# A change to a kernel

A Trainium2 kernel in raw Bass. Each change is traced through the code before it is run; then its result is given, and at the end why.

## The inputs

From the reference program:

~~~python
kernel_name = 'mk_adaln_attn_ffn_d1_seqx_r4_ac83b5'
~~~

The reference program's inputs, by name, type and shape:

~~~text
x: float32 [2, 1024, 256]
cond_8: float32 [2, 8]
L0_cond_W_base: float32 [256, 256]
L0_cond_b_base: float32 [256]
L0_cond_As: float32 [8, 16, 256]
L0_cond_Bs: float32 [8, 256, 16]
L0_attn_in_proj_w: float32 [1024, 256]
L0_attn_out_proj_w: float32 [256, 512]
L0_attn_conv_w_f: float32 [512, 4]
L0_attn_conv_b_f: float32 [512]
L0_attn_x_proj_w_f: float32 [48, 512]
L0_attn_dt_proj_w_f: float32 [512, 16]
L0_attn_dt_proj_b_f: float32 [512]
L0_attn_A_log_f: float32 [512, 16]
L0_attn_D_f: float32 [512]
L0_attn_conv_w_r: float32 [512, 4]
L0_attn_conv_b_r: float32 [512]
L0_attn_x_proj_w_r: float32 [48, 512]
L0_attn_dt_proj_w_r: float32 [512, 16]
L0_attn_dt_proj_b_r: float32 [512]
L0_attn_A_log_r: float32 [512, 16]
L0_attn_D_r: float32 [512]
L0_cond2_weight: float32 [8, 256, 256]
L0_cond2_mask: float32 [256, 256]
L0_cond2_bias: float32 [256]
L0_ffn_Wg: float32 [256, 8]
L0_ffn_bg: float32 [8]
L0_ffn_W1: float32 [8, 256, 1024]
L0_ffn_W2: float32 [8, 1024, 256]
L0_ffn_W3: float32 [8, 256, 1024]
~~~

## The kernel

This version passes the check below. Parts that the changes do not touch are left out, as marked.

~~~python
from contextlib import ExitStack
import numpy as np
import concourse.bass as bass
from concourse import mybir
F = mybir.dt.float32
I32 = mybir.dt.int32
U32 = mybir.dt.uint32
ALU = mybir.AluOpType
ACT = mybir.ActivationFunctionType
AX = mybir.AxisListType
NB, T, C = 2, 1024, 256
DI, NS, RK, KC = 512, 16, 16, 4
XD = RK + 2 * NS
E, H = 8, 1024
NTT = NB * T // 128
NT = (2 * NB * T + E * 127) // 128
PAD = KC - 1
NQ, NA = 2 * NB, 2 * NTT
TPB = T // 128
SL, TH = 64, T // 2
NU = NQ * SL
OWN_EVERY, OWN_AT = 4, 3
NR, ND, NH, NP, KD, LAG, EV, NW = 3, 3, 3, 3, 6, 2, 4, 3
def at(q, s):
# ... lines 25 to 32 stand in the diff
CONV_AT = {9 + 2 * m_: (0, m_, 1) for m_ in range(4)}
CONV_AT |= {i: (q_, g // 2, g % 2) for q_, slots in CONV_SLOTS.items() for g, i in enumerate(slots)}
XD_AT = {19: (0, 1), 50: (1, 0), 52: (1, 1), at(1, 38): (2, 0), at(1, 40): (2, 1), at(2, 42): (3, 0), at(2, 44): (3, 1)}
AHEAD = 8
KEEP_AT = {i + AHEAD + 1: q_ for i, (q_, h_) in XD_AT.items() if h_}
X1_AT = {0: (0, 1, 0), 1: (0, 1, 1), 56: (1, 0, 0), 57: (1, 0, 1), 59: (1, 1, 0), 60: (1, 1, 1)}
IN_AT = {5 + m_: (0, m_, 1) for m_ in range(4)}
# ... lines 40 to 57 stand in the diff
    "cf", "tli", "sh", "tl", "tend", "tst", "cmp", "eif", "eid", "bse", "pa0", "pa1", "pa2",
    "pt0", "pos0", "pt1", "pos1", "posi", "lo", "hi", "lof", "hif", "hit", "rhs", "hot0", "hot1", "hot2", "hot3",
    "inv", "tokf", "des0", "des1", "tok", "des"]
RT = {name: k + 1 for k, name in enumerate(ROUTE)}
def build(nc, d, out):
    ctx = ExitStack()
    with ctx:
        def sb(name, shape, dt=F):
            return ctx.enter_context(nc.sbuf_tensor(name, shape, dt))
        def sem(name):
            return ctx.enter_context(nc.semaphore("s_" + name))
# ... lines 69 to 79 left out
        Y = [ctx.enter_context(nc.psum_tensor(f"ps_y{j}", [128, TH], F)) for j in range(2)]
# ... lines 81 to 84 left out
        PS = Y + [DU, U] + DE + P2
        X_dram = nc.dram_tensor("X_scratch", (NB * T, C), F, kind="Internal").ap()
        bc_dram = nc.dram_tensor("bc_scratch", (NB * 2, 2 * NS, T), F, kind="Internal").ap()
        arena = sb("arena", [128, 42 * T + 8 * PAD])
        am = Arena(arena)
        X = [am.view(2, T) for _ in range(NB)]
        xp = am.view(4, T + 2 * PAD)
        xc = [am.view(4, T) for _ in range(2)]
        dt, ya = am.view(KD, TH), am.view(4, T)
        sc1, cdiag = am.view(2, TH), am.view(2, 4, 128)
# ... lines 95 to 100 stand in the diff
        first = Arena(ring.rearrange("p a b n t -> p (a b n t)"))
        asm, bst, bss, wbT = first.view(C), first.view(C), first.view(NB, C), first.view(2, C)
        ident = sb("ident", [128, 128])
        wrep = sb("wrep", [128, NB])
        wmT = sb("wmT", [128, NB, 2, C])
        bb = sb("bb", [128, 2])
        ipT = sb("ipT", [128, 2, 2 * DI])
        opT = sb("opT", [128, 4, C])
        cw = sb("cw", [128, 2, 4, KC])
        cb = sb("cb", [128, 2, 4])
        xpT = sb("xpT", [128, 2, 4, XD])
        dtT = sb("dtT", [RK, 2, DI])
        dtb = sb("dtb", [128, 2, 4])
        Al = sb("Al", [128, 2, 4, NS])
# ... lines 115 to 120 stand in the diff
        hlast = sb("hlast", [128, 4, NS])
        diag = sb("diag", [128, 4, 128])
        mx = sb("mx", [128, NTT, E])
        mi = sb("mi", [128, NTT, E], U32)
        ones_r, bias2, bgr = rows[:, 0:128], rows[:, 128:128 + C], rows[:, 128 + C:128 + C + E]
# ... lines 126 to 128 left out
        HB = [slice(0, 512), slice(512, 1024)]
# ... lines 130 to 146 left out
        eid, tok, dest = (af.view(NT).bitcast(I32) for _ in range(3))
        hot, hit, rhs = af.view(NA, 128), af.view(NA, NT), af.view(NA, 2, NT)
        inv, tokf, desf = af.view(2, NT), af.view(NT), af.view(NT)
        l_w0, l_x0, l_ip, l_w, l_w2c, l_x, l_rc = (sem("l_" + n) for n in ("w0", "x0", "ip", "w", "w2c", "x", "rc"))
        l_late = sem("l_late")
        l_dump, l_bc = sem("l_dump"), sem("l_bc")
        l_ring = [sem(f"l_ring{k}") for k in range(NR)]
        l_st = [sem(f"l_st{k}") for k in range(2 + 4)]
        l_w13 = [sem(f"l_w13_{k}") for k in range(NW)]
# ... lines 156 to 162 stand in the diff
            sem(n) for n in ("bss", "pwm", "wm", "An", "A", "dz", "pad", "gdw"))
        ac_cv0, dv_cv, ac_xc, ac_cd, ac_sp, ac_se, ac_ln, gp_dt = (
            sem(n) for n in ("cv0", "cv", "xc", "cd", "sp", "se", "ln", "dt"))
        ac_dA, dv_du, gp_du, dv_u, gp_u, dv_sA, dv_sB, ac_hl, gp_hc, pe_y = (
            sem(n) for n in ("dA", "du", "gdu", "u", "gu_", "sA", "sB", "hl", "hc", "y"))
# ... lines 168 to 174 stand in the diff
        def whole(t):
            return t[tuple(slice(None) for _ in t.shape)]
        def unit(i):
# ... lines 178 to 185 left out
        def cols_of(q, th):
            return slice(th * TH, th * TH + TH) if q % 2 == 0 else slice(T - th * TH - TH, T - th * TH)
        def nth_sum(q, th, m):
            return 8 * q + 4 * th + m + 1
        def has_x(e, q, m, h):
            if q == 0 and h == 0:
                e.wait_ge(ac_xc, m + 1)
# ... lines 193 to 202 stand in the diff
            e.wait_ge(full[p], k)
            return p
        def is_read(e, name):
            p, k = place[name]
            e.wait_ge(freed[p], k)
        blk = ctx.enter_context(nc.Block())
        @blk.tensor
        def _(e):
            def take(name, banks):
                p = min(banks, key=lambda c: taken[c])
                taken[p] = len(place) + 1
                if turns[p]:
                    e.wait_ge(freed[p], turns[p])
                turns[p] += 1
                place[name] = (p, turns[p])
                return p
            def is_free(name):
                p, k = place[name]
                e.wait_ge(freed[p], k)
            early, both_side = [0, 1, 2, 3, 6, 7], [6, 7]
            def x1(b, h, m, banks):
# ... lines 224 to 229 left out
                t.then_inc(full[p], 1)
            def in_proj(b, m, h, banks):
# ... lines 232 to 237 left out
                t.then_inc(full[p], 1)
            def x_rows(q, h, banks, ks=(0, 1, 2, 3)):
# ... lines 240 to 246 left out
                if ks[-1] == 3:
                    t.then_inc(full[p], 1)
            def conv(q, m, h, ks, banks):
# ... lines 250 to 259 left out
                if ks[-1] == KC - 1:
                    t.then_inc(full[p], 1)
            def step_width(q, th, m, banks):
                is_free(("xd", q, th))
                p = take(("dt", q, th, m), banks)
                e.matmul(PS[p][:, :], dtT[:, q % 2, m * 128:m * 128 + 128], xd[0:RK, HB[th]], start=True,
                         stop=True).then_inc(full[p], 1)
            def second_weight(b, g):
# ... lines 268 to 275 left out
                if g == E - 1:
                    t.then_inc(full[p], 1)
            def gate(b, h, m, banks):
                p = take(("z", b, h, m), banks)
                for k in range(2):
                    t = e.matmul(PS[p][:, :], ipT[:, k, DI + m * 128:DI + m * 128 + 128], X[b][:, k, HB[h]],
                                 start=(k == 0), stop=(k == 1))
                t.then_inc(full[p], 1)
            def out_block(b, h, mo, banks, ks=(0, 1, 2, 3)):
                if ks[0] == 0:
# ... lines 286 to 292 stand in the diff
                    t.then_inc(full[p], 1)
            def tile(b, i, banks):
                cols = slice(i * 128, i * 128 + 128)
                for m in range(2):
                    is_free(("o", b, i // 4, m))
                if (b, i) == (0, 4):
                    is_free(("wb", NB - 1))
                p = take(("x2", b, i), banks)
                for k in range(2):
                    e.matmul(PS[p][:, 0:C], X[b][:, k, cols], wbot[:, b, k, :], start=(k == 0), stop=False)
                e.matmul(PS[p][:, 0:C], ones_r, bias2, start=False, stop=True)
                for k in range(2):
                    t = e.transpose(PS[p][:, C + k * 128:C + k * 128 + 128], X[b][:, k, cols], ident[:, :])
                t.then_inc(full[p], 1)
            def tile_T(b, i, banks):
                sX = tile_buffers(b, i)[1]
                e.wait_ge(ac_X, TILE_NO[b, i] + 1)
                p = take(("XT", b, i), banks)
                for k in range(2):
                    t = e.transpose(PS[p][:, k * 128:k * 128 + 128], sX[:, k * 128:k * 128 + 128], ident[:, :])
                t.then_inc(full[p], 1)
            def tile_lg(b, i):
                sT, p = tile_buffers(b, i)[3], place["XT", b, i][0]
                e.wait_ge(ac_XT, TILE_NO[b, i] + 1)
                for k in range(2):
                    e.matmul(PS[p][:, 0:E], sT[:, k * 128:k * 128 + 128], wg[:, k, :], start=(k == 0), stop=False)
                e.matmul(PS[p][:, 0:E], ones_r, bgr, start=False, stop=True).then_inc(pe_lg, 1)
            def add(i):
                q, th, pr, n = unit(i)
                for j in range(2):
                    m = 2 * pr + j
# ... lines 324 to 330 stand in the diff
                                 stop=False).then_inc(pe_D, 1)
                    if n == 5 + j and q % 2:
                        e.wait_ge(ac_ev, nth_sum(q - 1, 1 - th, m))
                        e.matmul(Y[j][:, :], ident[:, :], ya[:, m, cols_of(q, th)], start=False, stop=False)
# ... lines 335 to 339 left out
                t.then_inc(pe_y, 1)
            e.wait_ge(l_w0, W0)
# ... lines 342 to 348 left out
            e.wait_ge(l_x0, WX)
# ... lines 350 to 356 left out
            e.wait_ge(l_w, W1)
# ... lines 358 to 365 left out
            e.wait_ge(l_late, WL)
            early_turns.extend(turns)
            taken[:] = [0] * 8
            for p in range(2):
                e.wait_ge(freed[p], turns[p])
            def side_work(i):
                side = both_side
# ... lines 373 to 380 left out
                if i in XD_AT:
                    x_rows(*XD_AT[i], side, (0, 1))
                if i - 1 in XD_AT:
                    x_rows(*XD_AT[i - 1], side, (2, 3))
                if i in X1_AT:
                    x1(*X1_AT[i], side)
                if i in IN_AT:
# ... lines 388 to 393 stand in the diff
                    out_block(*OUT_AT[i - 1], side, (2, 3))
                if i in TILE_AT:
                    tile(*TILE_AT[i], side)
                if i - 2 in TILE_AT:
# ... lines 398 to 425 stand in the diff
                             stop=True)
            mf = mm.rearrange("p a e -> p (a e)")
            e.wait_ge(dv_rt, RT["mm"])
# ... lines 429 to 436 stand in the diff
                    e.wait_ge(dv_rt, RT[f"hot{c // 8}"])
                t = e.matmul(PS[4][:, 0:2 * NT], hot[:, c, :], rhs[:, c, :, :].rearrange("p w i -> p (w i)"),
                             start=(c == 0), stop=(c == NA - 1))
            t.then_inc(pe_inv, 1)
            warm(4)
            def tx(i):
# ... lines 443 to 445 left out
                else:
                    e.wait_ge(dv_rt, RT["inv"])
# ... lines 448 to 483 left out
        def _(e):
            def x1(b, h):
                for m in range(2):
# ... lines 487 to 489 left out
                    e.activation(X[b][:, m, HB[h]], PS[p][:, :], ACT.Identity, bias=bb[:, m:m + 1]).then_inc(freed[p], 1)
            def in_proj(b, m, h):
# ... lines 492 to 495 left out
                e.activation(xp[:, m, PAD + h * 512:PAD + h * 512 + 512], PS[p][:, :], ACT.Copy).then_inc(freed[p], 1)
# ... lines 497 to 500 left out
            def first_silu(m):
                e.wait_ge(dv_cv, 3 * (m + 1))
                e.activation(xc[0][:, m, HB[0]], xc[0][:, m, HB[0]], ACT.Silu).then_inc(ac_xc, 1)
# ... lines 504 to 509 left out
            def silu(q, m, h):
# ... lines 511 to 516 left out
                e.activation(xc[q % 2][:, m, HB[1 - h if q % 2 else h]], x, ACT.Silu,
                             bias=cb[:, q % 2, m:m + 1]).then_inc(freed[p], 1)
            def x_rows(q, h):
# ... lines 520 to 524 left out
                e.activation(xd[:, HB[h]], PS[p][0:XD, :], ACT.Copy).then_inc(freed[p], 1)
            def step_width(q, th, m):
# ... lines 527 to 531 left out
                bias = dtb[:, q % 2, m:m + 1]
                e.activation(dt[:, width_at(q, th, m), :], PS[p][:, :], ACT.Relu, bias=bias).then_inc(ac_sp, 1)
                if k >= 2:
                    e.wait_ge(gp_dt, k - 1)
                e.activation(sc1[:, m % 2, :], PS[p][:, :], ACT.Abs, bias=bias).then_inc(freed[p], 1)
            def step_exp(q, th, pr):
                for j in range(2):
                    is_read(e, ("dt", q, th, 2 * pr + j))
                    e.activation(sc1[:, j, :], sc1[:, j, :], ACT.Exp, scale=-1.0).then_inc(ac_se, 1)
            def step_ln(q, th, pr):
                for j in range(2):
                    k = 8 * q + 4 * th + 2 * pr + j
                    e.wait_ge(ac_se, k + 1)
# ... lines 545 to 551 stand in the diff
                    e.wait_ge(gp_dt, 8 * q + 4 * th + 2 * pr + 2)
                if i < 2:
                    is_read(e, ("wb", i))
                for j in (1, 0):
                    m = 2 * pr + j
                    if j and i >= 2:
                        e.wait_ge(dv_sA, i - 1)
# ... lines 559 to 569 left out
            def keep_last(i):
# ... lines 571 to 573 left out
                e.activation(hlast[:, 2 * pr + j:2 * pr + 2, n], hh[:, i % NH, j:2, TH - 1], ACT.Copy).then_inc(ac_hl, 1)
            def evac(i):
                q, th, pr, n = unit(i)
                e.wait_ge(pe_y, i + 1)
                if q == 0 and th == 0:
                    is_full(e, ("wb", NB - 1))
                elif q == 2:
                    for mo in range(2):
                        is_full(e, ("o", 0, 0, mo))
                for j in range(2):
                    e.activation(ya[:, 2 * pr + j, cols_of(q, th)], Y[j][:, ::-1], ACT.Copy).then_inc(ac_ev, 1)
            def tile(b, i):
                st, sX, sB, sT = tile_buffers(b, i)
                p = is_full(e, ("x2", b, i))
                if st < 2 and TILE_NO[b, i] >= 2:
                    e.wait_ge(l_st[st], 32 * (TILE_NO[b, i] // 2))
                e.activation(sX, PS[p][:, 0:C], ACT.Copy).then_inc(ac_X, 1)
            def tile_T(b, i):
                st, sX, sB, sT = tile_buffers(b, i)
                p = is_full(e, ("XT", b, i))
                if st < 2 and TILE_NO[b, i] >= 2:
                    e.wait_ge(pe_lg, TILE_NO[b, i] - 1)
                e.activation(sT, PS[p][:, 0:C], ACT.Copy).then_inc(ac_XT, 1)
            e.wait_ge(l_x0, WX)
            x1(0, 0)
            e.wait_ge(l_w, W1)
# ... lines 600 to 613 left out
                conv_diag(0, m)
            e.wait_ge(dv_An, 1)
            for i in range(NU):
# ... lines 617 to 623 stand in the diff
                        q, th, pr = STEP_AT[i - 2 - w]
                        step_width(q, th, 2 * pr + w)
                if i - 4 in STEP_AT:
# ... lines 627 to 642 left out
                if i - 2 in IN_AT:
                    in_proj(*IN_AT[i - 2])
                if i - 2 in GATE_AT and i - 1 not in GATE_AT:
# ... lines 646 to 664 stand in the diff
                    e.wait_ge(pe_gu, 4 * (i - 2) + 4)
                e.activation(xsT[:, i % 2, :, :].rearrange("p k t -> p (k t)"), PS[4][:, 0:C], ACT.Copy).then_inc(ac_xT, 1)
            def silu_gu(i, c):
# ... lines 668 to 670 left out
                e.activation(sg[:, c, :], PS[c][:, :], ACT.Silu).then_inc(ac_sg, 1)
            def y_out(i):
# ... lines 673 to 675 left out
                e.activation(yo[:, i % 3, :], PS[7][:, 0:C], ACT.Copy).then_inc(ac_yo, 1)
# ... lines 677 to 686 left out
        def _(e):
            def first_conv(m, k):
# ... lines 689 to 693 left out
                e.scalar_tensor_tensor(acc, xp[:, m, k:k + TH], cw[:, 0, m, k:k + 1], acc, ALU.mult,
                                       ALU.add).then_inc(dv_cv, 1)
            def second_weights(b):
                p = is_full(e, ("wb", b))
                e.tensor_tensor(wbot[:, b, :, :].rearrange("p k o -> p (k o)"), X[1][:, 0, 0:512], PS[p][:, :],
                                ALU.mult).then_inc(freed[p], 1)
            def du(i):
# ... lines 701 to 705 left out
                e.tensor_tensor(DU[:, :], dt[:, width_at(q, th, 2 * pr), :], xc[q % 2][:, 2 * pr, HB[th]],
                                ALU.mult).then_inc(dv_du, 1)
            def u(i):
# ... lines 709 to 715 left out
                e.tensor_tensor(U[:, :], DU[:, :], ring[:, turn % NR, 0, i % 2, :], ALU.mult).then_inc(dv_u, 1)
            def scans(i):
# ... lines 718 to 727 left out
                e.tensor_tensor_scan(hh[:, i % NH, 1, :], DE[i % 2][:, :], uA[:, i // 2 % 2, i % 2, :],
                                     hlast[:, 2 * pr + 1, n:n + 1] if th else 0.0, ALU.mult, ALU.add).then_inc(dv_sA, 1)
                e.wait_ge(dv_u, i + 1)
                e.tensor_tensor_scan(U[:, :] if own(i) else hh[:, i % NH, 0, :], dA[:, i % ND, :], U[:, :],
                                     hlast[:, 2 * pr, n:n + 1] if th else 0.0, ALU.mult, ALU.add).then_inc(dv_sB, 1)
            def own_product(i):
# ... lines 734 to 736 left out
                if th == 0:
                    e.tensor_copy(hlast[:, 2 * pr, n:n + 1], U[:, TH - 1:TH]).then_inc(dv_hl, 1)
                if i >= NP:
                    e.wait_ge(pe_y, i - NP + 1)
                e.tensor_tensor(hc[:, i % NP, 0, :], U[:, :], ring[:, turn % NR, 1, i % 2, :], ALU.mult).then_inc(dv_hc, 1)
            def gated(b, h, m):
                p = place["z", b, h, m][0]
# ... lines 744 to 749 stand in the diff
                e.tensor_tensor(X[b][:, mo, HB[h]], PS[p][:, :], X[b][:, mo, HB[h]], ALU.add).then_inc(freed[p], 1)
            def tile(b, i):
                st, sX, sB, sT = tile_buffers(b, i)
                p = place["x2", b, i][0]
                e.wait_ge(ac_X, TILE_NO[b, i] + 1)
                if st < 2 and TILE_NO[b, i] >= 2:
                    e.wait_ge(l_st[st], 32 * (TILE_NO[b, i] // 2))
                e.tensor_tensor(sB, PS[p][:, C:2 * C], sX, ALU.add).then_inc(freed[p], 1)
            def tile_top(b, i):
                tt = b * TPB + i
                p = place["XT", b, i][0]
                e.wait_ge(pe_lg, TILE_NO[b, i] + 1)
                e.max(mx[:, tt, :], PS[p][:, 0:E]).then_inc(dv_mx, 1)
                e.wait_ge(dv_mx, TILE_NO[b, i] + 1)
                e.max_index(mi[:, tt, :], mx[:, tt, :], PS[p][:, 0:E]).then_inc(freed[p], 1)
            def small_work(i):
                if i in YG_AT:
                    gated(*YG_AT[i])
                if i - 2 in OUT_AT:
                    out_block(*OUT_AT[i - 2])
                if i - 2 in TILE_AT:
# ... lines 771 to 776 stand in the diff
            for b in range(NB):
                e.wait_ge(pe_wm, b + 1)
                e.tensor_tensor(wmT[:, b, :, :], PS[b][:, :].rearrange("p (k o) -> p k o", k=2), wbT[:, :, :],
                                ALU.add).then_inc(dv_wm, 1)
            e.wait_ge(ac_A, 1)
            e.tensor_scalar(An[:, :, :, :], An[:, :, :, :], -1.0, None, ALU.mult).then_inc(dv_An, 1)
# ... lines 783 to 787 left out
            for p in range(2, 4):
                if early_turns[p]:
                    e.wait_ge(freed[p], early_turns[p])
            for i in range(NU):
                if i % 16 == 0:
                    du(i)
                u(i)
                scans(i)
# ... lines 796 to 817 stand in the diff
            e.wait_ge(l_rc, 16)
            e.tensor_tensor(oh0, iot, idxf[:, :, 0:1].to_broadcast([128, NTT, E]), ALU.is_equal).then_inc(dv_rt, 1)
            e.tensor_tensor(oh1, iot, idxf[:, :, 1:2].to_broadcast([128, NTT, E]), ALU.is_equal).then_inc(dv_rt, 1)
            after("oh1")
            e.tensor_tensor(mm, oh0, oh1, ALU.add).then_inc(dv_rt, 1)
            e.wait_ge(ac_ex, 1)
            e.tensor_scalar(dn, ed, 1.0, None, ALU.add).then_inc(dv_rt, 1)
# ... lines 825 to 827 left out
            e.tensor_tensor(wt[:, 1, :], ed, wt[:, 0, :], ALU.mult).then_inc(dv_rt, 1)
# ... lines 829 to 831 left out
            for k in range(E):
                e.tensor_tensor_scan(cs[:, :, k], ones[:, 0:NTT], tot[:, :, k], 0.0, ALU.mult, ALU.add).then_inc(dv_rt, 1)
            after(f"cs{E - 1}")
            e.tensor_scalar(cf, cs[:, NTT - 1, :], 127.0, None, ALU.add).then_inc(dv_rt, 1)
# ... lines 836 to 842 left out
            e.tensor_tensor_scan(tend, ones[:, 0:E], tl, 0.0, ALU.mult, ALU.add).then_inc(dv_rt, 1)
# ... lines 844 to 849 left out
            e.tensor_reduce(eif, cmpt, AX.X, ALU.add).then_inc(dv_rt, 1)
            after("eif")
            e.tensor_scalar(eid[:, :], eif, -1.0, None, ALU.add).then_inc(dv_rt, 1)
            e.tensor_scalar(bse, tst, 128.0, None, ALU.mult).then_inc(dv_rt, 1)
# ... lines 854 to 856 left out
            e.tensor_tensor(pa, pa, PS[0][:, 0:128].rearrange("p (a e) -> p a e", e=E), ALU.add).then_inc(dv_rt, 1)
            after("pa1")
            e.tensor_tensor(pa, pa, bse.rearrange("p (o e) -> p o e", o=1).to_broadcast([128, NTT, E]),
                            ALU.add).then_inc(dv_rt, 1)
            after("pa2")
            e.tensor_tensor(pt, oh0, pa, ALU.mult).then_inc(dv_rt, 1)
            after("pt0")
            e.tensor_reduce(posf[:, 0, :], pt, AX.X, ALU.add).then_inc(dv_rt, 1)
            after("pos0")
            e.tensor_tensor(pt, oh1, pa, ALU.mult).then_inc(dv_rt, 1)
            after("pt1")
            e.tensor_reduce(posf[:, 1, :], pt, AX.X, ALU.add).then_inc(dv_rt, 1)
# ... lines 869 to 914 left out
        def _(e):
            def step_width(q, th, m):
# ... lines 917 to 920 left out
                e.tensor_tensor(w, w, sc1[:, m % 2, :], ALU.add).then_inc(gp_dt, 1)
            def du(turn):
# ... lines 923 to 928 left out
                e.tensor_tensor(duA, dt[:, width_at(q, th, m), :], xc[q % 2][:, m, HB[th]], ALU.mult).then_inc(gp_du, 1)
            def u(turn):
# ... lines 931 to 934 left out
                if turn >= 2:
                    e.wait_ge(dv_sA, 2 * turn - 2)
                e.tensor_tensor(uA[:, turn % 2, :, :], duA.rearrange("p (o t) -> p o t", o=1).to_broadcast([128, 2, TH]),
                                ring[:, turn % NR, 0, :, :], ALU.mult).then_inc(gp_u, 1)
            def product(i):
                turn = i // 2
                e.wait_ge(dv_sA if own(i) else dv_sB, i + 1)
                e.wait_ge(l_ring[turn % NR], 32 * (turn // NR + 1))
                if i >= NP:
                    e.wait_ge(pe_y, i - NP + 1)
                if own(i):
                    e.tensor_tensor(hc[:, i % NP, 1, :], hh[:, i % NH, 1, :], ring[:, turn % NR, 1, i % 2, :],
                                    ALU.mult).then_inc(gp_hc, 1)
                    return
                c = ring[:, turn % NR, 1, i % 2, :].rearrange("p (o t) -> p o t", o=1).to_broadcast([128, 2, TH])
                e.tensor_tensor(hc[:, i % NP, :, :], hh[:, i % NH, :, :], c, ALU.mult).then_inc(gp_hc, 1)
            e.memset(xp[:, 0, PAD:PAD + C], 0.0).then_inc(gp_dz, 1)
            e.memset(xp[:, :, 0:PAD], 0.0)
            e.memset(xp[:, :, PAD + T:], 0.0).then_inc(gp_pad, 1)
            e.wait_ge(l_w, W1)
            e.tensor_tensor(dgw, ident[:, :].rearrange("p (o f) -> p o f", o=1).to_broadcast([128, NB * E, 128]),
                            condb[:, :, :].rearrange("p b (g o) -> p (b g) o", o=1).to_broadcast([128, NB * E, 128]),
                            ALU.mult).then_inc(gp_dw, 1)
# ... lines 958 to 969 left out
                return v.rearrange("p (a o) -> p a o", o=1).to_broadcast([128, NA, n])
            e.wait_ge(dv_rt, RT["hit"])
# ... lines 972 to 977 stand in the diff
                e.indirect_dma_start(xi[:, i % 3, :], None, X_dram,
                                     bass.IndirectOffsetOnAxis(tok[:, i:i + 1], 0)).then_inc(l_xi[i % 3], 16)
            def add_out(i):
                e.wait_ge(ac_yo, i + 1)
                e.wait_ge(l_add, 16 * i) if i else e.wait_ge(l_dump, 16)
                e.indirect_dma_start(out, bass.IndirectOffsetOnAxis(dest[:, i:i + 1], 0), yo[:, i % 3, :], None,
                                     compute_op=ALU.add).then_inc(l_add, 16)
# ... lines 985 to 993 left out
        def _(e):
            for dst, k in ((wrep, "wrep"), (bst, "BsT"), (asm, "As2"), (wbT, "WbT")):
                e.dma_start(whole(dst), d[k]).then_inc(l_w0, 16)
            for dst, k in ((bb, "bb"), (X[0], "xT0")):
                e.dma_start(whole(dst), d[k]).then_inc(l_x0, 16)
            e.dma_start(whole(ipT), d["ipT"]).then_inc(l_ip, 16)
            for dst, k in ((cw, "cw"), (cb, "cb"), (xpT, "xpT"), (dtT, "dtT"), (dtb, "dtb"), (Al, "Al"), (Dd, "Dd"),
                           (ident, "ident"), (condb, "condb")):
                e.dma_start(whole(dst), d[k]).then_inc(l_w, 16)
            e.wait_ge(gp_dz, 1)
# ... lines 1004 to 1010 stand in the diff
                    is_read(e, ("xd", 0, h))
                    e.dma_start(bc_dram[0][:, HB[h]], xd[RK:XD, HB[h]]).then_inc(l_bc, 16)
                    return
                for half in range(2):
                    is_read(e, ("xd", q, half))
                e.dma_start(bc_dram[q], xd[RK:XD, :]).then_inc(l_bc, 16)
            def ring_load(turn):
# ... lines 1018 to 1025 left out
                for w in range(2):
                    e.dma_start(ring[:, turn % NR, w, :, :],
                                bc_dram[q:q + 1, w * NS + 2 * n2:w * NS + 2 * n2 + 2, HB[th]].to_broadcast(
                                    [128, 2, TH])).then_inc(l_ring[turn % NR], 16)
            def store(b, i):
                st, sX, sB, sT = tile_buffers(b, i)
                tt = b * TPB + i
                e.wait_ge(ac_X, TILE_NO[b, i] + 1)
                e.dma_start(X_dram[tt * 128:tt * 128 + 128, :], sX).then_inc(l_st[st], 16)
                is_read(e, ("x2", b, i))
                e.dma_start(out[tt * 128:tt * 128 + 128, :], sB).then_inc(l_st[st], 16)
            keep_rows(0, 0)
            for i in range(NU + AHEAD):
# ... lines 1039 to 1042 left out
                if i == 4:
                    for b in range(NB):
                        is_read(e, ("wb", b))
                    e.dma_start(X[1], d["xT1"]).then_inc(l_x, 16)
                if i in XT_AT:
                    b, h = XT_AT[i]
                    for m in range(4):
                        is_full(e, ("z", b, h, m))
                    e.dma_start(X[b][:, :, HB[h]], d[f"xT{b}"][:, :, HB[h]]).then_inc(l_x, 16)
                if i - AHEAD in TILE_AT:
                    store(*TILE_AT[i - AHEAD])
                if i == at(3, 32):
                    for m in range(2):
                        for h in range(2):
# ... lines 1057 to 1063 stand in the diff
                    e.wait_ge(pe_gu, 4 * (i - NW) + 4)
                for w, k in ((w1, "W1"), (w3, "W3")):
                    e.dma_start(w[:, i % NW, :, :], d[k][bass.ds(e13, 1)].rearrange("o p k h -> (o p) k h")).then_inc(
                        l_w13[i % NW], 16)
                if i >= NW:
                    e.wait_ge(pe_yy, i - NW + 1)
                e.dma_start(w2[:, i % NW, :, :], d["W2"][bass.ds(e13, 1)].rearrange("o p k h -> (o p) k h")).then_inc(
# ... lines 1071 to 1076 stand in the diff
            for i in range(1, NT):
                if i + 2 < NT:
                    load_13(i + 2)
            e.wait_ge(l_add, 16 * NT)
def layout(i):
    f = {k: np.asarray(v) for k, v in i.items()}
    ca = np.ascontiguousarray
# ... lines 1084 to 1099 left out
    o["xpT"] = both("x_proj_w", lambda a: a.T.reshape(4, 128, XD).transpose(1, 0, 2))
    o["dtT"] = both("dt_proj_w", lambda a: a.T)
    o["dtb"] = both("dt_proj_b", lambda a: a.reshape(4, 128).T)
    o["Al"] = both("A_log", lambda a: a.reshape(4, 128, NS).transpose(1, 0, 2))
    o["Dd"] = both("D", lambda a: a.reshape(4, 128).T)
    o["w2c"] = ca(f["L0_cond2_weight"].transpose(2, 0, 1).reshape(2, 128, E, C).transpose(1, 2, 0, 3).reshape(128, E, 512))
# ... lines 1106 to 1111 stand in the diff
    o["W2"] = ca(f["L0_ffn_W2"].reshape(E, 8, 128, C).transpose(0, 2, 1, 3))
    lanes = np.arange(128, dtype=np.float32)
    ids = np.tile(np.arange(NB * T, dtype=np.float32).reshape(NTT, 128).T + 1, (1, 2))
    o["rc"] = np.concatenate([
        np.broadcast_to(np.arange(E, dtype=np.float32), (128, NTT, E)).reshape(128, NTT * E),
# ... lines 1117 to 1134 left out
~~~

## The check

Each version is built for the chip and then run in the instruction-level simulator with its race detector on. The run must end, and the outputs must be finite and agree with the reference within bounds. A version can fail by a data race, a semaphore race, a deadlock, NaN or inf, wrong values, a read of memory that it has not written, or a refusal by the build. The simulator fills memory that was never written with NaN and refuses most reads of bytes that still belong to an earlier tile.

## Change 1, to the kernel above

~~~diff
--- before.py
+++ after.py
@@ -25,8 +25,8 @@
     return q * SL + s
 STEP_AT = {3: (0, 0, 1), 22: (0, 1, 0), 36: (0, 1, 1), 54: (1, 0, 0), at(1, 3): (1, 0, 1),
            at(1, 22): (1, 1, 0), at(1, 36): (1, 1, 1), at(1, 42): (2, 0, 0), at(2, 1): (2, 0, 1),
-           at(2, 18): (2, 1, 0), at(2, 33): (2, 1, 1), at(2, 46): (3, 0, 0), at(2, 58): (3, 0, 1),
-           at(3, 9): (3, 1, 0), at(3, 25): (3, 1, 1)}
+           at(2, 18): (2, 1, 0), at(2, 33): (2, 1, 1), at(2, 46): (3, 0, 0), at(2, 59): (3, 0, 1),
+           at(3, 8): (3, 1, 0), at(3, 28): (3, 1, 1)}
 CONV_SLOTS = {1: (24, 26, 30, 32, 38, 40, 44, 46),
               2: (at(1, 10), at(1, 12), at(1, 16), at(1, 18), at(1, 24), at(1, 26), at(1, 30), at(1, 32)),
               3: (at(1, 59), at(1, 61), at(2, 21), at(2, 23), at(2, 27), at(2, 29), at(2, 36), at(2, 38))}
@@ -40,18 +40,17 @@
 IN_AT |= {i: (1, k // 2, k % 2) for k, i in enumerate((62, 63, at(1, 1), at(1, 2), at(1, 5), at(1, 6), at(1, 8), at(1, 9)))}
 GATE_AT = {at(1, 44): (0, 1, 0), at(1, 45): (0, 1, 1), at(1, 49): (0, 1, 2), at(1, 50): (0, 1, 3),
            at(2, 3): (0, 0, 0), at(2, 4): (0, 0, 1), at(2, 8): (0, 0, 2), at(2, 9): (0, 0, 3),
-           at(3, 27): (1, 1, 0), at(3, 28): (1, 1, 1), at(3, 33): (1, 1, 2), at(3, 34): (1, 1, 3),
-           at(3, 60): (1, 0, 0), at(3, 62): (1, 0, 1)}
-LAST_GATES = [(1, 0, 2), (1, 0, 3)]
-GATES = list(GATE_AT.values()) + LAST_GATES
+           at(3, 30): (1, 1, 0), at(3, 31): (1, 1, 1), at(3, 35): (1, 1, 2), at(3, 36): (1, 1, 3)}
+GATES = list(GATE_AT.values())
+LATE_AT = {at(2, 57): 0, at(2, 61): 1, at(3, 6): 2, at(3, 10): 3}
 YG_AT = {g + 3: x for g, x in GATE_AT.items() if g + 3 < NU}
-XT_AT = {at(1, 56): (0, 1), at(2, 15): (0, 0), at(3, 40): (1, 1), NU + 1: (1, 0)}
+XT_AT = {at(1, 56): (0, 1), at(2, 15): (0, 0), at(3, 42): (1, 1), at(3, 55): (1, 0)}
 XT_NO = {(0, 1): 2, (0, 0): 3, (1, 1): 4, (1, 0): 5}
 OUT_AT = {at(1, 55): (0, 1, 0), at(1, 56): (0, 1, 1), at(2, 14): (0, 0, 0), at(2, 15): (0, 0, 1),
-          at(3, 39): (1, 1, 0), at(3, 40): (1, 1, 1)}
-TILE_AT = {at(2, 49): (0, 4), at(2, 53): (0, 5), at(2, 60): (0, 6), at(3, 0): (0, 7),
-           at(3, 4): (0, 0), at(3, 12): (0, 1), at(3, 16): (0, 2), at(3, 20): (0, 3),
-           at(3, 44): (1, 4), at(3, 48): (1, 5), at(3, 52): (1, 6), at(3, 56): (1, 7)}
+          at(3, 41): (1, 1, 0), at(3, 42): (1, 1, 1)}
+TILE_AT = {at(2, 49): (0, 4), at(2, 53): (0, 5), at(2, 62): (0, 6), at(3, 2): (0, 7),
+           at(3, 11): (0, 0), at(3, 15): (0, 1), at(3, 19): (0, 2), at(3, 23): (0, 3),
+           at(3, 46): (1, 4), at(3, 50): (1, 5), at(3, 54): (1, 6), at(3, 58): (1, 7)}
 TILES = list(TILE_AT.values()) + [(1, i) for i in range(4)]
 TILE_NO = {x: k for k, x in enumerate(TILES)}
 ROUTE = ["ed", "idx", "oh0", "oh1", "mm", "dn", "rc", "wt", "tot"] + [f"cs{e}" for e in range(E)] + [
@@ -95,6 +94,8 @@
         ring = am.view(NR, 2, 2, TH)
         dA, hh, hc = am.view(ND, TH), am.view(NH, 2, TH), am.view(NP, 2, TH)
         duA, uA = am.view(TH), am.view(2, 2, TH)
+        zl = [xp[:, m, 0:TH] for m in range(4)]
+        sTt = [xc[0][:, c, 2 * C:4 * C] for c in range(2)]
         dgw = hh.rearrange("p a j t -> p (a j t)")[:, 0:NB * E * 128].rearrange("p (k f) -> p k f", f=128)
         xd = am.view(T)
         xd, rows = xd[0:XD, :], xd[64:65, 0:128 + C + E]
@@ -115,6 +116,7 @@
         An = sb("An", [128, 2, 4, NS])
         Dd = sb("Dd", [128, 2, 4])
         wg = sb("wg", [128, 2, E])
+        b2c = sb("b2c", [128, 2])
         condb = sb("condb", [128, NB, E])
         wbot = sb("wbot", [128, NB, 2, C])
         stg = sb("stg", [128, 2, 3, C])
@@ -156,7 +158,7 @@
         l_w2 = [sem(f"l_w2_{k}") for k in range(NW)]
         l_xi = [sem(f"l_xi{k}") for k in range(3)]
         l_add = sem("l_add")
-        W0, W1, WX, WL = 4 * 16, 9 * 16, 2 * 16, 3 * 16
+        W0, W1, WX, WL = 4 * 16, 9 * 16, 2 * 16, 4 * 16
         full = [sem(f"full{p}") for p in range(8)]
         freed = [sem(f"freed{p}") for p in range(8)]
         dv_bss, pe_wm, dv_wm, dv_An, ac_A, gp_dz, gp_pad, gp_dw = (
@@ -168,7 +170,7 @@
         dv_hc, dv_hl = sem("dhc"), sem("dhl")
         ac_dgD, pe_D, ac_ev = (sem(n) for n in ("dgD", "D", "ev"))
         ac_z = sem("z")
-        ac_X, ac_XT, pe_lg, dv_mx = (sem(n) for n in ("X", "XT", "lg", "mx"))
+        ac_X, ac_XT, pe_lg, dv_mx, dv_top, dv_lg = (sem(n) for n in ("X", "XT", "lg", "mx", "top", "lgt"))
         dv_rt, ac_ex, pe_rx, gp_rw, pe_inv = (sem(n) for n in ("rt", "ex", "rx", "rw", "inv"))
         dv_xw, pe_tx, ac_xT, pe_gu, ac_sg, dv_hm, pe_yy, ac_yo = (
             sem(n) for n in ("xw", "tx", "xT", "gu", "sg", "hm", "yy", "yo"))
@@ -193,10 +195,7 @@
             else:
                 is_read(e, ("cv", q, m, 1 - h if q % 2 else h))
         def tile_buffers(b, i):
-            if (b, i // 4) != (1, 0):
-                return i % 2, stg[:, i % 2, 0, :], stg[:, i % 2, 1, :], stg[:, i % 2, 2, :]
-            sX, sB, sT = (xc[0][:, i, w * C:w * C + C] for w in range(3))
-            return 2 + i, sX, sB, sT
+            return i % 2, stg[:, i % 2, 0, :], stg[:, i % 2, 1, :], stg[:, i % 2, 2, :]
         place, turns, taken, early_turns = {}, [0] * 8, [0] * 8, []
         def is_full(e, name):
             p, k = place[name]
@@ -286,7 +285,10 @@
                     take(("o", b, h, mo), banks)
                 p = place["o", b, h, mo][0]
                 for k in ks:
-                    is_free(("z", b, h, k))
+                    if (b, h) == (1, 0):
+                        e.wait_ge(dv_lg, k + 1)
+                    else:
+                        is_free(("z", b, h, k))
                     t = e.matmul(PS[p][:, :], opT[:, k, mo * 128:mo * 128 + 128], ya[:, k, HB[h]],
                                  start=(k == 0), stop=(k == 3))
                 if ks[-1] == 3:
@@ -324,7 +326,10 @@
                     if n == 0:
                         if i >= 16:
                             qe, the, pre, _ = unit(i - 16)
-                            e.wait_ge(ac_ev, nth_sum(qe, the, 2 * pre + j))
+                            if qe == 3 and the:
+                                e.wait_ge(dv_lg, 2 * pre + j + 1)
+                            else:
+                                e.wait_ge(ac_ev, nth_sum(qe, the, 2 * pre + j))
                         e.wait_ge(ac_dgD, i // 16 * 2 + j + 1)
                         has_x(e, q, m, th)
                         e.matmul(Y[j][:, :], diag[:, 2 + j, :], xc[q % 2][:, m, HB[th]], start=True,
@@ -388,6 +393,8 @@
                     in_proj(*IN_AT[i], side)
                 if i in GATE_AT:
                     gate(*GATE_AT[i], side)
+                if i in LATE_AT:
+                    gate(1, 0, LATE_AT[i], side)
                 if i in OUT_AT:
                     out_block(*OUT_AT[i], side, (0, 1))
                 if i - 1 in OUT_AT:
@@ -398,28 +405,48 @@
                     tile_T(*TILE_AT[i - 2], side)
                 if i - 4 in TILE_AT:
                     tile_lg(*TILE_AT[i - 4])
+                if i >= NU - 2:
+                    out_block(1, 0, i - NU + 2, side, (0, 1))
+            def last_x2(i):
+                cols = slice(i * 128, i * 128 + 128)
+                p = take(("x2", 1, i), [2, 3, 6, 7])
+                for w in range(2):
+                    at_w = slice(w * C, w * C + C)
+                    for k in range(2):
+                        e.matmul(PS[p][:, at_w], X[1][:, k, cols], wbot[:, 1, k, :], start=(k == 0), stop=False)
+                    e.matmul(PS[p][:, at_w], ones_r, bias2, start=False, stop=(w == 0))
+                for k in range(2):
+                    t = e.matmul(PS[p][:, C + k * 128:C + k * 128 + 128], X[1][:, k, cols], ident[:, :], start=False,
+                                 stop=True)
+                t.then_inc(full[p], 1)
             for i in range(NU + LAG):
                 if i < NU:
                     side_work(i)
-                else:
-                    e.wait_ge(dv_sA, i - 1)
-                    gate(*LAST_GATES[i - NU], [4 + i - NU])
                 if i >= LAG:
                     add(i - LAG)
+            for k in (2, 3):
+                for mo in range(2):
+                    out_block(1, 0, mo, both_side, (k,))
+            e.wait_ge(dv_sA, NU)
             e.wait_ge(dv_sB, NU)
             e.wait_ge(dv_hc, owned(NU - 1))
-            every = [2, 3, 4, 5, 6, 7, 0, 1]
-            for mo in range(2):
-                out_block(1, 0, mo, every)
-            e.wait_ge(ac_ev, 8 * NQ)
+            for c in range(2):
+                take(("xT2", c), [2 + c])
+            for k in range(2):
+                is_free(("o", 1, 0, k))
+                for c in range(2):
+                    t = e.matmul(PS[2 + c][:, :], wbot[:, 1, k, c * 128:c * 128 + 128], X[1][:, k, HB[0]],
+                                 start=(k == 0), stop=(k == 1))
+                    if k == 1:
+                        t.then_inc(full[2 + c], 1)
+            take("lg", [4])
             for i in range(4):
-                tile(1, i, every)
-            for i in range(4):
-                tile_T(1, i, every)
-            for i in range(4):
-                tile_lg(1, i)
-            for p in range(8):
-                e.wait_ge(freed[p], turns[p])
+                for c in range(2):
+                    is_free(("xT2", c))
+                    e.matmul(PS[4][:, i * E:i * E + E], sTt[c][:, i * 128:i * 128 + 128], wg[:, c, :], start=(c == 0),
+                             stop=False)
+                e.matmul(PS[4][:, i * E:i * E + E], ones_r, bgr, start=False, stop=True).then_inc(pe_lg, 1)
+            last_x2(0)
             def warm(n):
                 for _ in range(n):
                     e.matmul(PS[5][:, :], ident[:, :], opT[:, 0:2, :].rearrange("p k o -> p (k o)"), start=True,
@@ -429,8 +456,10 @@
             e.wait_ge(l_rc, 16)
             e.matmul(PS[1][:, 0:128], ones, mf, start=True, stop=True).then_inc(pe_rx, 1)
             e.matmul(PS[0][:, 0:128], triu, mf, start=True, stop=True).then_inc(pe_rx, 1)
-            e.wait_ge(dv_rt, RT["eid"])
-            warm(6)
+            for i in range(1, 4):
+                last_x2(i)
+            for p in range(8):
+                e.wait_ge(freed[p], turns[p])
             e.wait_ge(gp_rw, 1)
             for c in range(NA):
                 if c % 8 == 0:
@@ -545,7 +574,10 @@
                     e.activation(sc1[:, j, :], sc1[:, j, :], ACT.Ln, bias=1.0).then_inc(ac_ln, 1)
             def gate(b, h, m):
                 p = is_full(e, ("z", b, h, m))
-                e.activation(PS[p][:, :], PS[p][:, :], ACT.Silu).then_inc(ac_z, 1)
+                if (b, h) == (1, 0):
+                    e.activation(zl[m], PS[p][:, :], ACT.Silu).then_inc(freed[p], 1)
+                else:
+                    e.activation(PS[p][:, :], PS[p][:, :], ACT.Silu).then_inc(ac_z, 1)
             def decay(i):
                 q, th, pr, n = unit(i)
                 if n == 0:
@@ -617,7 +649,7 @@
                 decay(i)
                 if i >= 2 and unit(i - 2)[1] == 0:
                     keep_last(i - 2)
-                if i >= EV and (i - EV) % 16 == 15:
+                if i >= EV and (i - EV) % 16 == 15 and i - EV < at(3, 32):
                     evac(i - EV)
                 for w in range(2):
                     if i - 2 - w in STEP_AT:
@@ -646,19 +678,20 @@
                     for g in (i - 3, i - 2):
                         if g in GATE_AT:
                             gate(*GATE_AT[g])
+                if i - 2 in LATE_AT:
+                    gate(1, 0, LATE_AT[i - 2])
                 if i - 2 in TILE_AT:
                     tile(*TILE_AT[i - 2])
                 if i - 4 in TILE_AT:
                     tile_T(*TILE_AT[i - 4])
-            for m in range(1, 4):
-                gate(1, 0, m)
-            evac(NU - 1)
-            for i in range(4):
-                tile(1, i)
-            for i in range(4):
-                tile_T(1, i)
+            p = is_full(e, ("xT2", 0))
+            e.wait_ge(l_late, WL)
+            e.activation(sTt[0], PS[p][:, :], ACT.Identity, bias=b2c[:, 0:1]).then_inc(freed[p], 1)
             e.wait_ge(dv_rt, RT["ed"])
             e.activation(ed, ed, ACT.Exp).then_inc(ac_ex, 1)
+            for i in range(4):
+                p = is_full(e, ("x2", 1, i))
+                e.activation(xc[0][:, i, 0:2 * C], PS[p][:, :], ACT.Copy).then_inc(freed[p], 1)
             def xT(i):
                 e.wait_ge(pe_tx, i + 1)
                 if i >= 2:
@@ -744,6 +777,10 @@
                 e.wait_ge(ac_z, GATES.index((b, h, m)) + 1)
                 e.wait_ge(ac_ev, nth_sum(2 * b + 1, 1 - h, m))
                 e.tensor_tensor(ya[:, m, HB[h]], ya[:, m, HB[h]], PS[p][:, :], ALU.mult).then_inc(freed[p], 1)
+            def last_gated(m):
+                e.wait_ge(pe_y, at(3, 32 + 16 * (m // 2) + 16))
+                is_read(e, ("z", 1, 0, m))
+                e.tensor_tensor(ya[:, m, HB[0]], Y[m % 2][:, ::-1], zl[m], ALU.mult).then_inc(dv_lg, 1)
             def out_block(b, h, mo):
                 p = is_full(e, ("o", b, h, mo))
                 e.wait_ge(l_x, 16 * XT_NO[b, h])
@@ -771,6 +808,9 @@
                     tile(*TILE_AT[i - 2])
                 if i - 4 in TILE_AT:
                     tile_top(*TILE_AT[i - 4])
+                if i == at(3, 50):
+                    for m in range(2):
+                        last_gated(m)
             e.wait_ge(l_w0, W0)
             for b in range(NB):
                 e.tensor_scalar(bss[:, b, :], bst[:, :], wrep[:, b:b + 1], 2.0, ALU.mult, ALU.mult).then_inc(dv_bss, 1)
@@ -796,22 +836,27 @@
                 if own(i):
                     own_product(i)
                 small_work(i)
-            for m in range(1, 4):
-                gated(1, 0, m)
+            for m in range(2, 4):
+                last_gated(m)
             for mo in range(2):
                 out_block(1, 0, mo)
+            p = is_full(e, ("xT2", 1))
+            e.wait_ge(l_late, WL)
+            e.tensor_scalar(sTt[1], PS[p][:, :], b2c[:, 1:2], None, ALU.add).then_inc(freed[p], 1)
             for i in range(4):
-                tile(1, i)
-            for i in range(4):
-                tile_top(1, i)
+                e.wait_ge(pe_lg, TILE_NO[1, i] + 1)
+                lg = PS[4][:, i * E:i * E + E]
+                e.max(mx[:, TPB + i, :], lg).then_inc(dv_mx, 1)
+                e.wait_ge(dv_mx, TILE_NO[1, i] + 1)
+                e.max_index(mi[:, TPB + i, :], mx[:, TPB + i, :], lg).then_inc(freed[4] if i == 3 else dv_top, 1)
             def after(name):
                 e.wait_ge(dv_rt, RT[name])
             def column(v, n):
                 return v.rearrange("p (a o) -> p a o", o=1).to_broadcast([128, NA, n])
-            for i in range(TPB):
+            for i in range(4, TPB):
                 is_read(e, ("XT", 1, i))
-            for k in range(2 + 4):
-                e.wait_ge(l_st[k], 32 * (6 if k < 2 else 1))
+            e.wait_ge(dv_top, 3)
+            is_read(e, "lg")
             e.tensor_tensor(ed, mx[:, :, 1], mx[:, :, 0], ALU.subtract).then_inc(dv_rt, 1)
             e.tensor_copy(idxf, mi[:, :, 0:2]).then_inc(dv_rt, 1)
             after("idx")
@@ -972,6 +1017,8 @@
             e.tensor_tensor(rhs[:, :, 1, :], hit, column(wt.rearrange("p s a -> p (s a)"), NT),
                             ALU.mult).then_inc(gp_rw, 1)
             e.wait_ge(dv_rt, RT["des"])
+            for k in range(2 + 4):
+                e.wait_ge(l_st[k], 32 * (6 if k < 2 else 1))
             def fetch(i):
                 if i >= 3:
                     e.wait_ge(dv_xw, i - 2)
@@ -1004,7 +1051,7 @@
             e.dma_start(out[NB * T:, :], xp[:, 0, PAD:PAD + C]).then_inc(l_dump, 16)
             e.dma_start(ya.rearrange("p a (g f) -> p (a g) f", g=2), d["w2c"]).then_inc(l_w2c, 16)
             e.dma_start(X[1][:, 0, 0:512], d["maskT"]).then_inc(l_w2c, 16)
-            for dst, k in ((wg, "wg"), (rows, "rows"), (opT, "opT")):
+            for dst, k in ((wg, "wg"), (rows, "rows"), (opT, "opT"), (b2c, "b2c")):
                 e.dma_start(whole(dst), d[k]).then_inc(l_late, 16)
             def keep_rows(q, h):
                 if q == 0:
@@ -1057,7 +1104,9 @@
                             is_read(e, ("x1", 1, m, h))
                     e.dma_start(rv.tensor[:, 0:rv.at], d["rc"]).then_inc(l_rc, 16)
             for i in range(4):
-                store(1, i)
+                is_read(e, ("x2", 1, i))
+                for dst, w in ((X_dram, 0), (out, 1)):
+                    e.dma_start(dst[T + i * 128:T + i * 128 + 128, :], xc[0][:, i, w * C:w * C + C]).then_inc(l_st[2 + i], 16)
             def load_13(i):
                 e13 = e.value_load(eid[0:1, i:i + 1], min_val=0, max_val=E - 1)
                 if i >= NW:
@@ -1071,6 +1120,9 @@
                     l_w2[i % NW], 16)
             e.wait_ge(dv_rt, RT["eid"])
             for i in range(3):
+                if i == 1:
+                    for k in range(4):
+                        e.wait_ge(l_st[2 + k], 32)
                 if i == 2:
                     e.wait_ge(l_xi[0], 16)
                 load_13(i)
@@ -1106,6 +1158,7 @@
     o["maskT"] = ca(f["L0_cond2_mask"].T.reshape(2, 128, C).transpose(1, 0, 2).reshape(128, 512))
     o["condb"] = ca(np.broadcast_to(cond, (128, NB, E)))
     o["rows"] = np.concatenate([np.ones(128, np.float32), f["L0_cond2_bias"], f["L0_ffn_bg"]])[None, :]
+    o["b2c"] = ca(f["L0_cond2_bias"].reshape(2, 128).T)
     o["wg"] = ca(f["L0_ffn_Wg"].reshape(2, 128, E).transpose(1, 0, 2))
     o["W1"] = ca(f["L0_ffn_W1"].reshape(E, 2, 128, H).transpose(0, 2, 1, 3))
     o["W3"] = ca(f["L0_ffn_W3"].reshape(E, 2, 128, H).transpose(0, 2, 1, 3))
~~~

### Trace

1. Hunks in diff order.
- STEP_AT: three slots move: (3,0,1) to 2/59, (3,1,0) to 3/8, (3,1,1) to 3/28.
- GATE_AT, LATE_AT, XT_AT, OUT_AT, TILE_AT: gates of (1,0) become LATE at 2/57, 2/61, 3/6, 3/10. The (1,1) gates, reload, outputs and several tiles shift.
- `zl` in xp, `sTt` in xc[0] cols 512:1024, new `b2c`, WL 3*16 to 4*16, new dv_top and dv_lg.
- `tile_buffers` loses its (1,0) case.
- PE: out_block waits dv_lg for (1,0); add waits dv_lg; late gates; out_block(1,0) in the loop; tail with xT2 in banks 2,3, `lg` in bank 4, and last_x2 in [2,3,6,7].
- ACT: late gate writes zl; the last two evacs go; sTt[0]; x2 copies to xc[0].
- DVE: last_gated, sTt[1], a new top-k loop over PS[4].
- GpSimd and sync: l_st waits move, new stores, a wait before load 1.
- layout: `b2c`.

2. Banks 6,7 near the late gates. Can PE block there? At 2/57 the older bank is x2(0,5)'s, freed by DVE at 55. Step width 2/59 takes XT(0,5)'s bank, freed at 57. The w=1 half at 60 takes the z bank, freed by ACT at 59. LATE 61 takes dt's bank, freed by ACT at 61, and nothing printed in that ACT iteration waits for PE's side work of 61. Tile 2/62 takes the other dt bank, freed by ACT at 62. Around 3/6, 3/8, 3/9, 3/10, 3/11 the frees come at 4, 6, 8, 10, 11. No cycle appears.

3. Gates (1,1) at 3/30, 31, 35, 36. ACT handles pairs at 33 and 38; YG at 33, 34, 38, 39. m=2,3 need evac(at(3,31)), done by ACT at 3/35. The guard `i - EV < at(3, 32)` keeps it. ac_z counts follow GATES, which now has 12 entries, and late gates increment freed instead. Counts agree.

4. zl over xp. Is xp still read? The last conv(3,...) is at 2/38 with its follow-up soon after. ACT writes zl at 2/59 after `is_full(e, ("z", b, h, m))`, raised by a later PE matmul. The Trainium skill (TensorE page) says matmuls complete in program order, so the conv reads are over. Closed.

5. last_gated. m=0,1 wait pe_y at(3,48)=240, that is add(239) done; m=2,3 wait at(3,64)=256. cols_of(3,1) is 0:512 = HB[0], which matches the ya destination, with the same reversal evac used. `is_read(e, ("z", 1, 0, m))` orders zl. PE's add(240) waits dv_lg 1 for j=0 and 2 for j=1 before restarting Y[j]: unit(224) has q=3, th=1, so the branch is taken.
DVE reaches this at i=242 after tile_top(1,4), which needs tile_lg at PE 242. In PE, side_work(242) precedes add(240), so tile_lg is not held by dv_lg. No deadlock.

6. X[1] half 0 reload at 3/55. Gates (1,0) are full long before, and `is_full` on all four is waited. Could l_x's fourth load be mixed with the fifth? Sync at 3/54 runs store(1,4), waiting ac_X for x2(1,4); PE issued that tile after is_free(("o",1,1,m)), so DVE had already passed its l_x wait of 64. Closed by that chain.

7. out_block(1,0) at i=254 and 255. The first takes x2(1,7)'s bank, freed by DVE at 252; the second takes XT(1,7)'s, freed by tile_top at 254. k=0,1 need dv_lg 1 and 2, met. k=2,3 after the loop need last_gated(2,3), which need pe_y 256 from add(255), issued before. Closed.

8. xT2. Banks 2,3 held DU and U. PE waits `dv_sB, NU` and dv_hc for the last own product; bank 4's DE use ends with `dv_sA, NU`. Output c accumulates k=0,1 in its own bank, and is_free(("o",1,0,k)) orders X[1][:,k]. ACT and DVE add b2c after l_late 64, and four late DMAs give 64. The result is the transposed x2 plus bias, the same quantity the old path fed to the gate.

9. The lg group. PE:
`for i in range(4): ... e.matmul(PS[4][:, i * E:i * E + E], ...)`, the last with `.then_inc(pe_lg, 1)`.
pe_lg was 12 after the twelve looped tiles. Trip i=0 writes columns 0:8 and raises it to 13. The is_free waits on xT2 are already met, so trip 1 writes columns 8:16 at once, then 16:24, then 24:32.
DVE: `e.wait_ge(pe_lg, TILE_NO[1, i] + 1)`, TILE_NO = 12..15, so i=0 passes at 13 and runs `e.max(mx[:, TPB + i, :], lg)` on PS[4][:, 0:8].
Does anything hold PE's trip 1 until DVE has read? dv_mx is waited only by DVE. dv_top is incremented by max_index and waited only by DVE. freed[4] comes only at i=3. None is in PE's loop.
So with pe_lg at 13, DVE reads bank 4, all partitions, while PE writes other columns of the same bank and quadrants. The PSUM page of the Trainium skill says a TensorE write and a VectorE read in one bank and quadrant collide even at disjoint columns, and that the guard must be by bank, not address. The middle trip i=2 (pe_lg 15 against writes of 24:32) is equally open; only i=3 is safe. The columns' values are separately ordered, so this is a bank conflict, not a byte overlap.

10. Did the looped path avoid this? `tile_lg` there writes a bank, increments once, and that bank has no further PE write until freed. DVE's `tile` waits ac_X before touching the bank ACT reads. The new loop alone shares one bank among four separately released groups.

11. `start=(c == 0)` in trip 1 clears written bits of the whole bank, but trip 0 is finished and data stays. Values are right apart from the conflict.

12. last_x2. w=0 fills 0:256. w=1 restarts and fills 256:512, then ident matmuls accumulate X transposed onto set bits. One full increment at the end, so ACT reads only afterwards. Banks by oldest taken: 7, 6, 2, 3, each freed by DVE or ACT earlier. ACT's copies follow its ed exp, and ed needs only lg, so no cycle. xc[0] cols 0:512 do not meet sTt's 512:1024.

13. Stores wait is_read x2 for all four before load_13(0), so X[1] and wbot reads are finished by then. Whether load 0 or the DVE routing buffers lie over xc[0] is decided in left-out arena lines. GpSimd waits all l_st before fetching X_dram.

14. Weighing. The one fault that follows from printed lines is step 9: three of four trips leave PE writes and DVE reads of PS[4] unordered. Timetable, counts and tail dependencies close. The forecast is a PSUM bank conflict reported as a race; the remaining doubt is whether it is detected at disjoint columns.

Verdict before the run: it fails with a data race (chance of passing: 32 in 100).

### Result

The version failed with a data race.

~~~text
PsumBankConflict: PSUM bank conflict (core 0): DVE READ(ps_de0) and the earlier PE WRITE(ps_de0) both use PSUM bank 4, partitions 0-31, and nothing orders them: the earlier instruction is PE instruction #1003 and engine DVE is only synchronized with PE instructions through #995.
Prior Instruction I-1911 :  PE Matmult wait:S[s_freed3]>=2 out=[dt.float32@ps_de0_set+24:[[512, 128], [1, 8]]] in=[dt.float32@wg_set+8:[[16, 128], [1, 8]], dt.float32@arena_set+10136:[[43032, 128], [1, 128]]] start_tensor_calc=False stop_tensor_calc=False tile_size=(128, 128) tile_position=(0, 0) 
Current Instruction I-10137 : DVE Max wait:S[s_lg]>=13 out=[dt.float32@mx_set+64:[[128, 128], [1, 8]]] in=[dt.float32@ps_de0_set:[[512, 128], [1, 8]]]  update:S[s_mx]++1
~~~

## Trying a fix

Step 9 found it. DVE's Max waits `s_lg` >= 13, which covers PE through #995, trip 0. PE #1003 is the `c=1` matmul of trip 3, at `ps_de0_set+24`, bank 4. Every DVE read of that bank must wait for `pe_lg` 16.

~~~diff
--- before.py
+++ after.py
@@ -845,5 +845,5 @@
             e.tensor_scalar(sTt[1], PS[p][:, :], b2c[:, 1:2], None, ALU.add).then_inc(freed[p], 1)
             for i in range(4):
-                e.wait_ge(pe_lg, TILE_NO[1, i] + 1)
+                e.wait_ge(pe_lg, TILE_NO[1, 3] + 1)
                 lg = PS[4][:, i * E:i * E + E]
                 e.max(mx[:, TPB + i, :], lg).then_inc(dv_mx, 1)
~~~

`TILE_NO[1, 3] + 1` is 16, raised by PE's last write of the group, so the reads of all four trips follow all twelve matmuls. PE's trips wait only for the two `xT2` banks, which ACT and DVE free before this loop, so no cycle arises. `freed[4]` still covers PE's later use of the bank. The remaining risk is a hidden second fault: the moved `l_st` waits and the tail's buffers in `xc[0]` rest on arena lines that are left out. Chance of passing: 76 in 100.

The patched version stopped with an error in the simulator.

~~~text
RuntimeError: I-1921: start=False matmul into ps1 outside an open accumulation group in that PSUM bank (none started, already stopped, or the data belongs to another group): missing start=True?
~~~

### A second try, on top of the first

The run stops at another fault, with no report of the bank 4 conflict; the first cause stands. I-1921 follows I-1911, the `c=1` matmul of `lg` trip 3, by ten, so it lies in `last_x2(0)`; `ps1` is likely one of the two `P2` banks. There, `w=0` starts and stops its group. `w=1` starts a new one over columns 256:512, and its bias matmul leaves it open. Then the two `ident` matmuls, to 256:384 and 384:512, both carry `start=False` and `stop=True`. The one for `k=0` closes the group, so the one for `k=1` comes after the stop. It is the only `start=False` matmul in the function that follows a stop. The repair can leave the group open until `k=1`; another `start=True` would overwrite the product instead of adding. The same line serves tiles 1 to 3.

~~~diff
--- before.py
+++ after.py
@@ -418,5 +418,5 @@
                 for k in range(2):
                     t = e.matmul(PS[p][:, C + k * 128:C + k * 128 + 128], X[1][:, k, cols], ident[:, :], start=False,
-                                 stop=True)
+                                 stop=(k == 1))
                 t.then_inc(full[p], 1)
             for i in range(NU + LAG):
~~~

With `stop=(k == 1)`, the group begun at `w=1` stays open through both additions and is closed by the matmul that raises `full[p]`, so ACT reads a finished bank. The `k=0` addition was accepted into part of the open group, so the narrower range should not matter. No count or wait changes. The risk left is a later fault that this stop hid, in the stores, the loads or routing buffers over `xc[0]`, where arena lines are left out. Chance of passing: 79 in 100.

The patched version passed the check.

The run confirms that the patched version passes the check; it was not run on a chip. One wait orders the DVE reads of all four trips after PE's `lg` group. "must wait for `pe_lg` 16" is too strong, as PE could wait for each read instead. The `stop` edit closes the second group after its last addition; by the Trainium skill's PSUM page, that flag changes nothing on trn2. The second edit therefore only satisfies the simulator's check; the fault that a chip could meet is removed by the first try's wait.

## Why change 1 failed

The deciding rule, which step 9 took from the PSUM page and the message reports, is that accesses of two engines must be ordered by bank and 32-partition quadrant, not by address. Before the change each of the last tiles took a bank through `take`, and DVE touched its logits only after PE's last write there.

The second rule is the simulator's, for matmuls written as these are: one with `start=False` must fall in a group still open in its bank, and a `stop=True` closes that group even for columns not yet added to. The old `tile` put transposes, not additions, after its `stop=True`.

A chip would be harmed too by the bank conflict if the accesses overlap in time: the PSUM page gives `PSUM_COLLISION`, status 1004, and mostly wrong data for readers. Not run.

The trace in hindsight. The forecast was right about the result. Step 9 decided it, and its three open trips recount correctly.

Step 12 is false where it says "ed needs only lg": before `ed`, DVE also runs `is_read(e, ("XT", 1, i))` for i = 4 to 7. The conclusion of no cycle is not upset by those reads, which come from the earlier loop.

Step 14 is false where it calls step 9 "The one fault that follows from printed lines". Step 12 looked at the bits that the `ident` matmuls add onto, and not at `stop=True` on both of them, which stopped the first try's run.

The result settles step 14's doubt: disjoint columns are detected. Step 13 left the arena overlap to left-out lines, and the patched version's pass shows no fault there.

To carry over. When several PE groups are packed into one PSUM bank and each releases a reader on another engine, check that PE's next write to that bank, in the same quadrants, waits for the previous read, or that the reader waits for PE's last write. Disjoint columns do not order them. For the simulator, check also that in each group only the last matmul carries the stop.
